# A change to a kernel

A Trainium2 kernel in raw Bass. Each change is traced through the code before it is run; then its result is given, and at the end why.

## The inputs

The reference program's inputs, by name, type and shape:

~~~text
x: float32 [8, 256, 512]
ctx_2048: float32 [8, 256, 512]
L0_xattn_Wh: float32 [4, 128, 128]
L0_xattn_wg_w: float32 [512, 512]
L0_xattn_wo_w: float32 [512, 512]
L0_xattn_gn_gamma: float32 [512]
L0_xattn_gn_beta: float32 [512]
L0_ffn_w1: float32 [1408, 512]
L0_ffn_w2: float32 [512, 1408]
L0_ffn_w3: float32 [1408, 512]
L1_xattn_Wi: float32 [1536, 16]
L1_xattn_bi: float32 [16]
L1_xattn_Wf: float32 [1536, 16]
L1_xattn_bf: float32 [16]
L1_xattn_ln_scale: float32 [512]
L1_ffn_norm_w: float32 [512]
L1_ffn_gate_w: float32 [32, 512]
L1_ffn_w13: float32 [32, 512, 512]
L1_ffn_w2: float32 [32, 256, 512]
L1_ffn_shared_gate_w: float32 [512, 256]
L1_ffn_shared_up_w: float32 [512, 256]
L1_ffn_shared_down_w: float32 [256, 512]
~~~

## The kernel

This version passes the check below. Parts that the changes do not touch are left out, as marked.

~~~python
from contextlib import ExitStack, contextmanager
import numpy as np
import concourse.bass as bass
from concourse import mybir
ALU = mybir.AluOpType
ACT = mybir.ActivationFunctionType
AX = mybir.AxisListType
F32 = mybir.dt.float32
F32R = mybir.dt.float32r
BF16 = mybir.dt.bfloat16
I32 = mybir.dt.int32
U32 = mybir.dt.uint32
ds = bass.ds
P = 128
B, S, D = 8, 256, 512
KD = D // P
CB = S // P
T = B * S
NT = T // P
LN_EPS = 1e-5
# ... lines 21 to 27 left out
NH = 16
DH = D // NH
HG = P // DH
NG = NH // HG
M_EPS = 1e-6
MASKED = -1e30
NE, TOPK, FI = 32, 4, 256
# ... lines 35 to 39 left out
class Steps:
    def __init__(self, eng, sem):
        self.eng, self.sem, self.n, self.base = eng, sem, 0, 0
    def did(self, ins):
        ins.then_inc(self.sem, 1)
        self.n += 1
    def settle(self):
        self.eng.wait_ge(self.sem, self.base + self.n)
    def then(self, ins):
        self.did(ins)
        self.settle()
    @contextmanager
    def loop(self, lo, hi, per):
        before = self.n
# ... lines 54 to 71 left out
    before = (r[:, None] < r[None, :]).astype(np.float32)
# ... lines 73 to 78 left out
def program(nc, a, out, upto=99):
    with ExitStack() as top:
        held = [ExitStack(), []]
        def sem(name):
            held[1].append(held[0].enter_context(nc.semaphore(name)))
            return held[1][-1]
# ... lines 85 to 97 left out
        def psum(st, name, shape, dt=F32):
            return st.enter_context(nc.psum_tensor(name, shape, dt))
        def sbuf(st, name, shape, dt=F32):
            return st.enter_context(nc.sbuf_tensor(name, shape, dt))
        x = sbuf(top, "x_res", [P, NT, D])
        ident = sbuf(top, "ident", [P, P])
        powers = sbuf(top, "powers", [P, 2])
# ... lines 105 to 112 left out
        with ExitStack() as st:
# ... lines 114 to 116 left out
            with ExitStack() as sr:
                retention(nc, sr, sem, sbuf, psum, a, x, x_rows, ctx_rows, ident, powers, tern, w_mean, raw, kt_d, vc_d, upto)
            if upto >= 2:
                bit_ffn(nc, st, sem, sbuf, psum, a, x, ident, powers, tern, w_mean, early)
        clear_semaphores()
        if upto >= 3:
            tail = Tail(front, sbuf)
            rows = Rows(nc, front, sem, sbuf)
            with ExitStack() as st:
                mlstm(nc, st, sem, sbuf, psum, scratch_dram, a, x, ident, powers, early, tail, rows, kt_d, vc_d, upto)
        if upto >= 4:
            with ExitStack() as st:
                experts(nc, st, sem, sbuf, psum, scratch_dram, y_d, a, x, ident, powers, early[2], early[3], tail, rows, out)
# ... lines 130 to 137 left out
class Norm:
    def __init__(self, nc, st, sem, sbuf, name, lanes):
        self.nc = nc
        self.st6 = sbuf(st, f"{name}_st6", [P, lanes, 6])
        self.mv = sbuf(st, f"{name}_mv", [P, lanes, 2])
        self.ve = sbuf(st, f"{name}_ve", [P, lanes])
        self.rstd = sbuf(st, f"{name}_rstd", [P, lanes])
        self.var_ready = sem(f"{name}_var_ready")
        self.rstd_ready = sem(f"{name}_rstd_ready")
    def stats(self, steps, sources, eps):
        for c, src in enumerate(sources):
            steps.did(self.nc.vector.bn_stats(self.st6[:, c, :], src))
        steps.settle()
        self.nc.vector.tensor_copy(self.ve[:, 0:1], self.st6[:, 0, 0:1])
        for c in range(len(sources)):
            steps.did(self.nc.vector.bn_aggr(self.mv[:, c, :], self.st6[:, c, :]))
        steps.settle()
        self.nc.vector.tensor_scalar(self.ve[:, 0:len(sources)], self.mv[:, 0:len(sources), 1], eps, None,
                                     ALU.add).then_inc(self.var_ready, 1)
    def power(self, pool, powers, n, lanes):
        pool.wait_ge(self.var_ready, n)
        self.nc.gpsimd.tensor_tensor(self.rstd[:, 0:lanes], self.ve[:, 0:lanes],
                                     powers[:, 0:1].to_broadcast([P, lanes]), ALU.pow).then_inc(self.rstd_ready, 1)
def retention(nc, st, sem, sbuf, psum, a, x, x_rows, ctx_rows, ident, powers, tern, w_mean, raw, kt_d, vc_d, upto):
# ... lines 162 to 175 left out
    def abs_sum(act, j, src):
        act.wait_ge(raw_in[j], 16)
        nc.scalar.activation(tern[names[j]][:], src[:], ACT.Abs, accum_out=rsum[:, j:j + 1]).then_inc(abs_done, 1)
    def mean(pool, steps, j):
# ... lines 180 to 183 left out
        nc.gpsimd.tensor_tensor(wrec[:, j:j + 1], m, powers[:, 1:2], ALU.pow).then_inc(mean_ready, 1)
# ... lines 185 to 202 left out
    with ExitStack() as sa:
# ... lines 204 to 211 left out
        xn = sbuf(sa, "xn", [P, CB, D])
# ... lines 213 to 217 left out
        norm = Norm(nc, sa, sem, sbuf, "ln0", CB)
# ... lines 219 to 263 left out
        def _(pool):
            steps = Steps(pool, pool_step)
            nc.gpsimd.memset(zeros[:], 0.0).then_inc(fill_done, 1)
            nc.gpsimd.memset(powers[:, 0:1], -0.5).then_inc(fill_done, 1)
            nc.gpsimd.memset(powers[:, 1:2], -1.0).then_inc(fill_done, 1)
# ... lines 269 to 277 left out
        def _(dve):
            steps = Steps(dve, dve_step)
            def normalise(b, i, u):
# ... lines 281 to 283 left out
                dve.wait_ge(norm.rstd_ready, b + 1)
                for c in range(CB):
                    nc.vector.tensor_scalar(xn[:, c, :], x[:, ds(CB * b + c, 1), :], norm.mv[:, c, 0:1],
                                            norm.rstd[:, c:c + 1], ALU.subtract, ALU.mult).then_inc(xn_ready, 1)
# ... lines 288 to 413 left out
    with ExitStack() as sb_:
# ... lines 415 to 424 left out
        norm = Norm(nc, sb_, sem, sbuf, "gn", CB)
# ... lines 426 to 441 left out
        def _(pool):
# ... lines 443 to 445 left out
            nc.gpsimd.tensor_tensor(wrec[:, 1:3], w_mean[:, 1:3], powers[:, 1:2].to_broadcast([P, 2]),
                                    ALU.pow).then_inc(mean_ready, 1)
# ... lines 448 to 511 left out
        def _(dve):
            steps = Steps(dve, dve_step)
            def normalise(b, between=None):
# ... lines 515 to 518 left out
                dve.wait_ge(norm.rstd_ready, b + 1)
                for c in range(CB):
                    nc.vector.tensor_scalar(y[:, c, :], o_bank[c][:], norm.mv[:, c, 0:1], norm.rstd[:, c:c + 1],
# ... lines 522 to 563 left out
def bit_ffn(nc, st, sem, sbuf, psum, a, x, ident, powers, tern, w_mean, early):
# ... lines 565 to 568 left out
    xn = sbuf(st, "f_xn", [P, D])
# ... lines 570 to 595 left out
    norm = Norm(nc, st, sem, sbuf, "ln1", 1)
# ... lines 597 to 630 left out
    def _(sp):
        wraw, bias, lns, future = early
        for k, n in enumerate(("Wi", "Wf")):
            sp.dma_start(wraw[:, :, k * NH:(k + 1) * NH],
                         a["L1_xattn_" + n].rearrange("(k p) n -> p k n", p=P)).then_inc(early_in, 16)
        for k, n in enumerate(("bi", "bf")):
            sp.dma_start(bias[k * NH:(k + 1) * NH, :],
# ... lines 638 to 643 left out
    def _(pool):
# ... lines 645 to 647 left out
        def scales(t, par):
            pool.wait_ge(xs_ready, t + 1)
            after(pool, u_used, t - 1)
            nc.gpsimd.tensor_tensor(d13[:, par], deq[:, par:par + 1].to_broadcast([P, 2]), w_mean[:, 0:2],
                                    ALU.mult).then_inc(d_ready, 1)
        def moments(t):
            norm.power(pool, powers, t + 1, 1)
            after(pool, xn_ready, t)
            nc.gpsimd.tensor_tensor(nmean[:], norm.mv[:, 0, 0:1], minus[:], ALU.mult).then_inc(nmean_ready, 1)
            pool.wait_ge(norm.rstd_ready, t + 1)
            pool.wait_ge(nmean_ready, t + 1)
            nc.gpsimd.tensor_tensor(nmr[:], nmean[:], norm.rstd[:, 0:1], ALU.mult).then_inc(nmr_ready, 1)
# ... lines 660 to 729 left out
    def _(act):
        def normal(t):
            act.wait_ge(nmr_ready, t + 1)
            after(act, xq_ready, t)
            nc.scalar.activation(xn[:], x[:, ds(t, 1), :].rearrange("p o d -> p (o d)"), ACT.Identity,
                                 bias=nmr[:], scale=norm.rstd[:, 0:1]).then_inc(xn_ready, 1)
        def grid_x(t):
            act.wait_ge(xs_ready, t + 1)
            act.wait_ge(xn_ready, t + 1)
            nc.scalar.activation(xn[:], xn[:], ACT.Identity, bias=round_up[:], scale=scl[:]).then_inc(xa_ready, 1)
# ... lines 740 to 789 left out
    def _(dve):
        steps = Steps(dve, dve_step)
        nc.vector.tensor_copy(identb[:], ident[:]).then_inc(idb_ready, 1)
        def spread(src, bigs, step, scale, ready):
            steps.then(nc.vector.tensor_reduce(bigs[:], src[:], AX.X, ALU.max, apply_absolute_value=True))
            steps.then(nc.vector.tensor_scalar(step, bigs[:], Q_EPS, 1.0 / 127.0, ALU.max, ALU.mult))
            nc.vector.reciprocal(scale[:], step).then_inc(ready, 1)
        def integers(dst, src, done):
            nc.vector.tensor_scalar(dst[:], src[:], ROUND, 127.0, ALU.subtract, ALU.min).then_inc(done, 1)
        def moments(t):
            after(dve, xn_ready, t)
            norm.stats(steps, [x[:, ds(t, 1), :]], LN_EPS)
        def spread_x(t, par):
# ... lines 803 to 805 left out
            spread(xn, big, deq[:, par:par + 1], scl, xs_ready)
        def integers_x(t):
            dve.wait_ge(xa_ready, t + 1)
            after(dve, xqt_ps, t)
            integers(xq, xn, xq_ready)
# ... lines 811 to 827 left out
        def tile(t, par):
            inner = not isinstance(t, int)
            if inner or t >= 2:
                steps.settle()
# ... lines 832 to 858 left out
        steps.settle()
# ... lines 860 to 862 left out
class Tail:
    W = DH + 1
    def __init__(self, st, sbuf):
        n = CB * NH
        self.all = sbuf(st, "tail", [P, 4096])
# ... lines 868 to 871 left out
        heads = lambda v: v.rearrange("p (c h e) -> p c h e", c=CB, h=NH)
        columns = lambda v: v.rearrange("p (c h) -> p c h", c=CB)
        self.raw, self.h, self.sq = heads(take(n * self.W)), heads(take(n * DH)), heads(take(n * DH))
        self.nrm, self.nrm2, self.var, self.rs, self.floor = (columns(take(n)) for _ in range(5))
        self.last_h = self.sq
        self.last_nrm, self.last_nrm2, self.last_var, self.last_rs = (columns(take(n)) for _ in range(4))
        self.gw = take(D)[0:NE]
class Rows:
    def __init__(self, nc, st, sem, sbuf):
        self.both = sbuf(st, "e_rows", [P, 4 * CB * D])
# ... lines 882 to 891 stand in the diff
    W = DH + 1
    WIDE = 3
    negm_d = scratch_dram("negm_d", [BH, S])
# ... lines 895 to 897 left out
    xn = sbuf(st, "m_xn", [P, CB, D])
    aq = rows.both[:, 0:2 * KD * S].rearrange("p (u k n) -> p u k n", u=2, k=KD)
    ak = rows.both[:, 2 * KD * S:].rearrange("p (u k n) -> p u k n", u=2, k=KD)
    gts = sbuf(st, "m_gts", [2 * NH, B, S])
# ... lines 902 to 907 left out
    nm = sbuf(st, "h_negm", [P, 2, NH, 3, P])
    gst = sbuf(st, "h_g", [P, 2, CB, NH])
    va = sbuf(st, "h_v", [P, 2, CB, NH + WIDE - 1, W])
    dm = sbuf(st, "h_d", [P, 2, HG, 3, P])
    cm = sbuf(st, "h_c", [P, 2, HG, 3 * P])
    hr = [sbuf(st, "h_raw", [P, CB, NH, W])[:], tail.raw]
    hb = tail.h
    sq, nrm, nrm2, var, rs = tail.sq, tail.nrm, tail.nrm2, tail.var, tail.rs
# ... lines 916 to 918 left out
    gbank = [t[:].rearrange("p c h w -> p (c h w)")[0:2 * NH, 0:S] for t in pvb]
# ... lines 920 to 925 left out
    q_stored = [sem(f"m_q_stored{u}") for u in range(2)]
# ... lines 927 to 934 left out
    (fills, dve_step, g_staged, v_staged, masked, d_ready, qk_ps, c_ready, pv_ps, h_sb, h_read, scaled,
     sq_ready, var_ready, rs_ready, factor_ready, pool_step) = (
        sem("h_" + n) for n in ("fills", "dve_step", "g_staged", "v_staged", "masked", "d_ready", "qk_ps",
                                "c_ready", "pv_ps", "h_sb", "h_read", "scaled", "sq_ready",
                                "var_ready", "rs_ready", "factor_ready", "pool_step"))
    block = st.enter_context(nc.Block())
    OPEN = 2
    HF = NH // 2
# ... lines 943 to 952 left out
    def part(n):
        return slice(BB * NH * n, BB * NH * (n + 1))
    @block.sync
    def _(sp):
# ... lines 957 to 959 left out
        def store_q(b):
            sp.wait_ge(xt_sb, 2 * b + 2)
            sp.dma_start(qt_d[b:b + 1].rearrange("b p n -> p (b n)"),
                         aq[:, b % 2].rearrange("p k n -> p (k n)")).then_inc(q_stored[b % 2], 16)
        def gate_rows(b):
            sp.wait_ge(g_sb, b + 1)
            for k, dst in enumerate((ig, fg)):
                sp.dma_start(dst[NH * b:NH * (b + 1), :], gts[NH * k:NH * (k + 1), b, :]).then_inc(rows_in[b // BB], 16)
# ... lines 968 to 973 left out
        def decay_rows(b, u, lo, hi):
            sp.dma_start(nm[:, u, lo:hi, 0:2, :].rearrange("p h c s -> p h (c s)"),
                         negm_d[ds(b * NH + lo, hi - lo), :].rearrange("(o h) s -> o h s", o=1)
# ... lines 977 to 987 left out
        for b in range(B - 1):
# ... lines 989 to 993 left out
            if b == 5:
                store_negm(0)
                sp.wait_ge(q_stored[0], 16)
# ... lines 997 to 1001 left out
        decay_rows(0, 0, HF, NH)
# ... lines 1003 to 1006 left out
        for u in range(2):
            sp.wait_ge(q_stored[u], 16 * (B // 2))
# ... lines 1009 to 1019 left out
        sp.dma_start(rows.nw[:], a["L1_ffn_norm_w"].rearrange("(o d) -> o d", o=1).partition_broadcast(P)
                     .rearrange("p o d -> p (o d)")).then_inc(rows.e_in, 16)
        sp.dma_start(tail.gw, a["L1_ffn_gate_w"]).then_inc(rows.e_in, 16)
    @block.gpsimd
    def _(pool):
        for b in range(B):
            norms[b % 2].power(pool, powers, b // 2 + 1, CB)
        steps = Steps(pool, pool_step)
        nc.gpsimd.memset(va[:], 1.0).then_inc(fills, 1)
        def weigh(b, u):
            pool.wait_ge(h_sb, NG * b + NG)
            nc.gpsimd.tensor_tensor(hb, hr[u][:, :, :, 0:DH],
                                    lns[:].rearrange("p (h e) -> p h e", e=DH).unsqueeze(1).to_broadcast([P, CB, NH, DH]),
                                    ALU.mult).then_inc(scaled, 1)
        def finish(b, u):
            weigh(b, u)
            pool.wait_ge(var_ready, OPEN + b + 1)
            nc.gpsimd.tensor_tensor(rs.rearrange("p c h -> p (c h)"), var.rearrange("p c h -> p (c h)"),
                                    powers[:, 0:1].to_broadcast([P, CB * NH]), ALU.pow).then_inc(rs_ready, 1)
            pool.wait_ge(rs_ready, OPEN + b + 1)
            nc.gpsimd.tensor_tensor(rs, rs, nrm, ALU.mult).then_inc(factor_ready, 1)
            pool.wait_ge(factor_ready, OPEN + b + 1)
            pool.wait_ge(scaled, OPEN + b + 1)
            steps.then(nc.gpsimd.tensor_tensor(hb, hb, rs.unsqueeze(3).to_broadcast([P, CB, NH, DH]), ALU.mult))
            mine = x[:, ds(CB * b, CB), :]
            steps.then(nc.gpsimd.tensor_tensor(mine, mine, hb.rearrange("p c h e -> p c (h e)"), ALU.add))
        for opened in (rs_ready, factor_ready, scaled):
            pool.sem_inc(opened, OPEN)
# ... lines 1048 to 1058 stand in the diff
        def queries(b):
            u = b % 2
            if b >= 2:
                act.wait_ge(q_stored[u], 16 * (b // 2))
# ... lines 1063 to 1078 left out
        def stage_g(b, m, u):
            after(act, c_ready, 2 * NG * (b - 1))
            nc.scalar.copy(gst[:, u], g_t[:, :, ds(b * NH, NH)]).then_inc(g_staged, 1)
        def stage_v(b, m, u):
            act.wait_ge(v_ld[u], 16 * m + 16)
            nc.scalar.copy(va[:, u, :, 0:NH, 0:DH], cx[:, u].rearrange("p c (h e) -> p c h e", e=DH)).then_inc(v_staged, 1)
# ... lines 1085 to 1095 left out
        def take(b, k, u):
            if k == 0:
                act.wait_ge(h_read, OPEN + b - 1)
                act.wait_ge(scaled, OPEN + b - 1)
            act.wait_ge(pv_ps, NG * b + k + 1)
            nc.scalar.copy(hr[u][:, :, HG * k:HG * (k + 1), :], pvb[k % 2][:, :, 0:HG, :]).then_inc(h_sb, 1)
        def square(b, u):
            act.wait_ge(h_sb, NG * b + NG)
            act.wait_ge(var_ready, OPEN + b)
            act.wait_ge(factor_ready, OPEN + b)
            nc.scalar.activation(nrm, hr[u][:, :, :, DH], ACT.Abs).then_inc(h_read, 1)
            nc.scalar.activation(sq, hr[u][:, :, :, 0:DH], ACT.Square).then_inc(sq_ready, 1)
        def batch(b, m, u, first=False, final=False):
            for k in range(NG):
                if k < NG - 1:
                    decays(b, k + 1, u)
                elif not final:
# ... lines 1113 to 1124 left out
            if not final:
# ... lines 1126 to 1135 left out
        stage_g(0, 0, 0)
        decays(0, 0, 0)
        gates(B - 1)
# ... lines 1139 to 1148 stand in the diff
        def turn(b):
            u = b % 2
            for c in range(CB):
# ... lines 1152 to 1154 left out
                for k in range(KD):
                    last = nc.tensor.transpose(qk[:, 2 * u + c, k * P:(k + 1) * P], xn[:, c, k * P:(k + 1) * P], ident[:])
# ... lines 1157 to 1179 left out
        def spread_rows():
# ... lines 1181 to 1183 left out
            for j in range(HG):
                last = nc.tensor.matmul(opening[:, j], ident[r, j:j + 1].to_broadcast([BH // 2, P]), negm[r, :], start=True, stop=True)
            last.then_inc(spread, 1)
        def scores(b, k, u):
            n = NG * b + k
            for j in range(HG):
                if j % HH == 0:
                    after(pe, c_ready, 2 * n - 1 + j // HH)
                r = slice(DH * j, DH * (j + 1))
# ... lines 1193 to 1235 left out
    def _(dve):
        gate_steps = Steps(dve, g_step)
        def moments(b):
            norms[b % 2].stats(a_steps, [x[:, CB * b + c, :] for c in range(CB)], LN_EPS)
        def normalise(b):
            norm = norms[b % 2]
            dve.wait_ge(norm.rstd_ready, b // 2 + 1)
            for c in range(CB):
                if b:
                    dve.wait_ge(xt_ps, 2 * (b - 1) + c + 1)
                nc.vector.tensor_scalar(xn[:, c, :], x[:, CB * b + c, :], norm.mv[:, c, 0:1],
                                        norm.rstd[:, c:c + 1], ALU.subtract, ALU.mult).then_inc(xn_ready, 1)
# ... lines 1248 to 1260 left out
        def floor_columns():
            nc.vector.tensor_scalar(floor_t, tg[:, 1], M_EPS, None, ALU.add).then_inc(t_sb, 1)
        steps = Steps(dve, dve_step)
        def mask(m, k, u):
            heads = slice(HG * k, HG * (k + 1))
            dve.wait_ge(rows_ld[u][k // 2], 16 * m + 16)
            nc.vector.tensor_tensor(nm[:, u, heads, 0::2, :], nm[:, u, heads, 0:2, :],
                                    later.unsqueeze(1).unsqueeze(1).to_broadcast([P, HG, 2, P]),
                                    ALU.add).then_inc(masked, 1)
        def first_mask():
            dve.wait_ge(spread, 1)
            nc.vector.tensor_copy(nm[:, 0, 0:HG, 1, :], opening[:, :, P:S])
            nc.vector.tensor_tensor(nm[:, 0, 0:HG, 0::2, :], opening.rearrange("p h (c s) -> p h c s", s=P),
                                    future[:].unsqueeze(1).unsqueeze(1).to_broadcast([P, HG, 2, P]),
                                    ALU.add).then_inc(masked, 1)
        def weigh(b, k):
# ... lines 1277 to 1279 left out
            for f in range(2):
                heads = slice(HH * f, HH * (f + 1))
                dve.wait_ge(qk_ps, 2 * n + f + 1)
                nc.vector.scalar_tensor_tensor(cm[:, k % 2, heads], qk[:, heads, 0:3 * P], float(DH) ** -0.5,
                                               dm[:, k % 2, heads].rearrange("p j c n -> p j (c n)"),
                                               ALU.mult, ALU.mult).then_inc(c_ready, 1)
        def norms_of(b):
            dve.wait_ge(h_read, OPEN + b + 1)
            steps.then(nc.vector.scalar_tensor_tensor(nrm, nrm, M_EPS, floor_t[:, :, ds(b * NH, NH)], ALU.add, ALU.max))
            steps.then(nc.vector.reciprocal(nrm, nrm))
        def variance(b):
            dve.wait_ge(sq_ready, b + 1)
            dve.wait_ge(rs_ready, OPEN + b)
            steps.did(nc.vector.tensor_reduce(var, sq, AX.X, ALU.add))
        def scale(b):
            steps.then(nc.vector.tensor_tensor(nrm2, nrm, nrm, ALU.mult))
            steps.then(nc.vector.scalar_tensor_tensor(var, var, 1.0 / DH, nrm2, ALU.mult, ALU.mult))
            nc.vector.tensor_scalar(var, var, M_EPS, None, ALU.add).then_inc(var_ready, 1)
        def first_rows():
            dve.wait_ge(g_ps, B)
            dve.wait_ge(q_stored[0], 16 * (B // 2))
            dve.wait_ge(rows.norm.rstd_ready, 1)
            for c in range(CB):
# ... lines 1303 to 1308 stand in the diff
                if k < NG - 2:
                    mask(m, k + 2, u)
                elif not final:
                    mask(m + u, k + 2 - NG, 1 - u)
                if k == 1 and not first:
                    norms_of(b - 1)
                if k == 2 and not first:
# ... lines 1316 to 1324 stand in the diff
                    gate_scan(1)
            if first:
                gate_columns(1)
# ... lines 1328 to 1343 left out
        dve.sem_inc(h_read, OPEN)
        dve.sem_inc(var_ready, OPEN)
        first_mask()
        mask(0, 1, 0)
# ... lines 1348 to 1364 stand in the diff
    route = lists[:, 0:2 * ROUTES].rearrange("p (n m) -> p n m", n=2)
    unit_tile, unit_col = (lists[:, j * ROUTES:(j + 1) * ROUTES] for j in (2, 3))
    at = [0]
    def dead_rows(size):
        at[0] += size
        return rows.both[:, at[0] - size:at[0]]
# ... lines 1371 to 1387 left out
            out=xg[q][s], out_offset=None, in_=r_d, in_offset=bass.IndirectOffsetOnAxis(ap=ix[q][:, s:s + 1], axis=0),
            bounds_check=T - 1, oob_is_err=False).then_inc(got[q][s], 16)
    def load_w2(eng, e, u):
# ... lines 1391 to 1399 stand in the diff
        gwt = sbuf(sr, "gate_wt", [P, KD, NE])
# ... lines 1401 to 1407 stand in the diff
        last_sq = gated[:].rearrange("p u f (a e) -> p (u f a) e", e=DH).rearrange("p (c h) e -> p c h e", c=CB)
        cst = sbuf(sr, "rt_cst", [P, C_ALL - C_BEF])
        beforeb = sbuf(sr, "rt_before", [P, P], BF16)
# ... lines 1411 to 1433 left out
        ohs = tail.all[:].bitcast(BF16).rearrange("p (q k c n) -> p q k c n", q=DEEP, k=TOPK, c=2)
# ... lines 1435 to 1464 left out
        zero_row = sbuf(sr, "rt_zero_row", [NE, D])
# ... lines 1466 to 1469 left out
        w_in, gwt_ps, gwt_sb, r_ps, rt_sb, l_ps, l_sb, g_ps, u_ps, sil_ready, av_ready, d_ps, added = (
            sem("e_" + n) for n in ("w_in", "gwt_ps", "gwt_sb", "r_ps", "rt_sb", "l_ps", "l_sb", "g_ps", "u_ps",
# ... lines 1472 to 1477 left out
        lost_ready, lost_ps, fills, w_ready, tab_ps, turn_ps, token_ready, turned_ready, same_ps, pos_taken = (
            sem("rt_" + n) for n in ("lost_ready", "lost_ps", "fills", "w_ready", "tab_ps", "turn_ps", "token_ready",
                                     "turned_ready", "same_ps", "pos_taken"))
        rest_out, rows_out, wts_out = sem("rt_rest_out"), sem("rt_rows_out"), sem("rt_wts_out")
        t_sq, t_var, t_scaled, t_rs, t_done, sixth = (
            sem("t_" + n) for n in ("sq", "var", "scaled", "rs", "done", "sixth"))
# ... lines 1484 to 1487 left out
        def _(sp):
# ... lines 1489 to 1493 left out
            for b in range(B):
                if b == 3:
                    sp.wait_ge(fills, 3)
                    for s in range(2):
                        sp.dma_start(y_d[s][T + P:, :], zero_row[:]).then_inc(rest_out, 16)
                sp.wait_ge(xl_ready, b + 1)
                sp.dma_start(token_rows(y_d[1], b), xl[:, b % 2]).then_inc(xl_out[b % 2], 16)
                sp.wait_ge(r_ready, b + 1)
# ... lines 1502 to 1518 left out
            for u in range(2):
                sp.wait_ge(xl_out[u], 16 * (B // 2))
        @block.gpsimd
# ... lines 1522 to 1531 stand in the diff
                                        ALU.mult).then_inc(t_scaled, 1)
            def tail_power(c):
                pool.wait_ge(t_var, 1)
                nc.gpsimd.tensor_tensor(tail.last_rs[:, c], tail.last_var[:, c], powers[:, 0:1].to_broadcast([P, NH]),
                                        ALU.pow).then_inc(t_rs, 1)
# ... lines 1537 to 1559 stand in the diff
            pool.wait_ge(r_ps, B)
            for u in range(2):
                pool.wait_ge(xl_out[u], 16 * (B // 2))
                pool.wait_ge(r_out[u], 16 * (B // 2))
            for q in range(2):
                for s in range(2):
                    nc.gpsimd.memset(xg[q][s], 0.0).then_inc(fills, 1)
            pool.wait_ge(fills, 7)
            pool.wait_ge(rows_out, 1)
            for q in range(2):
                pool.wait_ge(ix_ready, q + 1)
                pool.sem_inc(ticks, 1)
                for s in range(2):
# ... lines 1573 to 1584 stand in the diff
                    last = nc.scalar.copy(rt[:, :, S * b + c * P:S * b + (c + 1) * P],
                                          tbank[c][:].rearrange("p (k n) -> p k n", n=P))
                last.then_inc(rt_sb, 1)
            def silu(b):
# ... lines 1589 to 1592 left out
            def hot(t):
                q = t % DEEP
                act.wait_ge(hi_ready, t + 1)
                if t >= DEEP:
                    act.wait_ge(hot_used, t - DEEP + 1)
                nc.scalar.activation(ohs[:, q, :, 0, :], ohhi[:, t % HI_DEEP], ACT.Copy, scale=unit[:, 0:1])
# ... lines 1599 to 1606 stand in the diff
                if b == 2:
                    silu(0)
                if b == 4:
# ... lines 1610 to 1631 left out
        def _(pe):
# ... lines 1633 to 1635 left out
            pe.wait_ge(fills, 2)
            nc.tensor.matmul(tab[:].rearrange("p n m -> p (n m)"), zerob[:, 0:P], zerob[:], start=True, stop=False,
                             skip_group_check=True)
            def turn(b):
                pe.wait_ge(r_ready, b + 1)
# ... lines 1641 to 1750 left out
        def _(dve):
            steps = Steps(dve, dve_step)
            def tail_variance():
                own = tail.raw[:, :, :, DH]
                steps.then(nc.vector.scalar_tensor_tensor(tail.last_nrm, own, -1.0, own, ALU.mult, ALU.max))
                steps.then(nc.vector.scalar_tensor_tensor(tail.last_nrm, tail.last_nrm, M_EPS, tail.floor, ALU.add, ALU.max))
                steps.then(nc.vector.reciprocal(tail.last_nrm, tail.last_nrm))
                dve.wait_ge(t_sq, 1)
                steps.did(nc.vector.tensor_reduce(tail.last_var, last_sq, AX.X, ALU.add))
                steps.then(nc.vector.tensor_tensor(tail.last_nrm2, tail.last_nrm, tail.last_nrm, ALU.mult))
                steps.then(nc.vector.scalar_tensor_tensor(tail.last_var, tail.last_var, 1.0 / DH, tail.last_nrm2, ALU.mult, ALU.mult))
                nc.vector.tensor_scalar(tail.last_var, tail.last_var, M_EPS, None, ALU.add).then_inc(t_var, 1)
            def tail_add():
                dve.wait_ge(t_scaled, 1)
                dve.wait_ge(t_rs, CB)
                steps.then(nc.vector.tensor_tensor(tail.last_rs, tail.last_rs, tail.last_nrm, ALU.mult))
                steps.then(nc.vector.tensor_tensor(tail.last_h, tail.last_h, tail.last_rs.unsqueeze(3).to_broadcast([P, CB, NH, DH]), ALU.mult))
                last = x[:, CB * (B - 1):CB * B, :]
# ... lines 1769 to 1775 stand in the diff
                    dve.wait_ge(xl_out[b % 2], 16 * (b // 2))
                for c in range(CB):
# ... lines 1778 to 1793 stand in the diff
                dve.wait_ge(l_ps, b + 1)
                nc.vector.tensor_copy(logits[:, CB * b:CB * (b + 1), :],
                                      lbank[:, 0:CB * NE].rearrange("p (c n) -> p c n", n=NE)).then_inc(l_sb, 1)
# ... lines 1797 to 1808 left out
            for b in range(B):
                if b:
                    rows_of(b)
                if b + 1 < B:
                    normal(b + 1)
                if b == 0:
# ... lines 1815 to 1827 stand in the diff
                    tail_variance()
                if b == 3:
                    middle(0)
# ... lines 1831 to 1841 left out
            steps.settle()
# ... lines 1843 to 1848 left out
            steps.settle()
            for t in range(NT - CB, NT):
                steps.did(nc.vector.max_index(i8[:, t, :], m8[:, t, :], logits[:, t, :]))
            nc.vector.tensor_tensor(ex[:], logits[:], m8[:, :, 0:1].to_broadcast([P, NT, NE]),
                                    ALU.subtract).then_inc(ex_in, 1)
            steps.settle()
            steps.then(nc.vector.tensor_copy(ef[:], i8[:, :, 0:TOPK]))
            for k in range(TOPK):
                steps.did(nc.vector.tensor_tensor(oh[:, k], iota[:, 0:NE].unsqueeze(1).to_broadcast([P, NT, NE]),
                                                  ef[:, :, k:k + 1].to_broadcast([P, NT, NE]), ALU.is_equal))
            middle(2)
            steps.settle()
# ... lines 1861 to 1869 left out
            steps.then(nc.vector.reciprocal(es[:], es[:]))
            steps.did(nc.vector.memset(weights[:, :, NE:], 1.0))
            steps.then(nc.vector.tensor_tensor(weights[:, :, 0:NE], ex[:], es[:].unsqueeze(2).to_broadcast([P, NT, NE]), ALU.mult))
# ... lines 1873 to 1902 left out
            steps.did(nc.vector.tensor_copy(utile_w[:, 3], wcol[:].to_broadcast([P, P])))
# ... lines 1904 to 1906 left out
            steps.did(nc.vector.tensor_copy(utile_w[:, 0], first[:].to_broadcast([P, P])))
            steps.did(nc.vector.tensor_copy(utile_w[:, 2], spare[:].to_broadcast([P, P])))
            steps.did(nc.vector.tensor_scalar(unit2[:], unit[:], float(ROUTES), None, ALU.add))
            steps.then(nc.vector.tensor_copy(utile_w[:, 1], utile[:].to_broadcast([P, P])))
# ... lines 1911 to 1913 left out
            steps.then(nc.vector.scalar_tensor_tensor(pos[:], starts[:].unsqueeze(1).to_broadcast([P, NT, NE]), float(P),
# ... lines 1915 to 1919 left out
            for k0 in range(0, TOPK, 2):
                for k in range(k0, k0 + 2):
                    steps.did(nc.vector.tensor_tensor(prod[:, k - k0], oh[:, k], pos[:], ALU.mult))
                steps.settle()
                for k in range(k0, k0 + 2):
                    steps.did(nc.vector.tensor_reduce(pk[:, :, k], prod[:, k - k0], AX.X, ALU.add))
                steps.settle()
# ... lines 1927 to 1974 left out
            nc.vector.tensor_copy(final_row[:], turn_bank[:, P - 1:P].to_broadcast([P, P])).then_inc(turned_ready, 1)
# ... lines 1976 to 1983 left out
    with ExitStack() as se:
# ... lines 1985 to 1991 left out
        eo = [[tail.all[:, D * (2 * q + s):D * (2 * q + s + 1)] for s in range(2)] for q in range(2)]
# ... lines 1993 to 1997 left out
        EARLY = 6
# ... lines 1999 to 2004 left out
        slot_lo = tail.all[:, 5 * D:5 * D + 2 * P].rearrange("p (s m) -> p s m", s=2)
# ... lines 2006 to 2010 left out
        final = tail.all[:, 4 * D:5 * D]
        final_rows = [tail.all[0:NE, D * (6 + h):D * (7 + h)] for h in range(2)]
        four = tail.all[0:NE, 5 * D + 2 * P:5 * D + 3 * P].rearrange("p (g e) -> p g e", g=4)
# ... lines 2014 to 2024 left out
        OPEN = 2
# ... lines 2026 to 2035 left out
        def _(pool):
# ... lines 2037 to 2042 left out
            def scatter(r, q, s):
# ... lines 2044 to 2047 left out
                pool.wait_ge(eo_sb, OPEN + 2 * r + s + 1)
# ... lines 2049 to 2099 left out
        def _(pe):
# ... lines 2101 to 2115 left out
            def turn_act(i, s):
                pe.wait_ge(av_ready, OPEN + 2 * i + s + 1)
# ... lines 2118 to 2120 left out
            def down(i, s, e, between=None):
# ... lines 2122 to 2125 left out
                pe.wait_ge(eo_sb, OPEN + 2 * i + s - 1)
# ... lines 2127 to 2135 left out
            for opened in (xt_ps, at_ps, eo_ps):
                pe.sem_inc(opened, OPEN)
# ... lines 2138 to 2163 left out
            def add_slots(c, s):
                for t in range(c * R, (c + 1) * R):
                    rows = hot_early[:, t, :] if s == 0 and t < EARLY else hot[s][:, t, :]
                    nc.tensor.matmul(tile_of(t), rows, eop[s][0], start=s == 0, stop=False)
                    nc.tensor.matmul(tile_of(t), rows, eop[s][1], start=False, stop=False)
            def add_lost(c):
                for t in range(c * R, (c + 1) * R):
                    g = t % 4 * NE
                    last = nc.tensor.matmul(tile_of(t), lost_t[g:g + NE, t // 4, :], final[g:g + NE, :],
# ... lines 2173 to 2203 left out
        def _(act):
            def turned(i, q, s, first=False):
                j = 2 * i + s
                act.wait_ge(xt_ps, OPEN + j + 1)
                if not first:
                    act.wait_ge(av_ready, OPEN + j - 1)
                nc.scalar.copy(rw[:, s:s + 1], xg[q][s][:, ds(D + column_of(act, j), 1)]).then_inc(rw_ready, 1)
                nc.scalar.copy(xt[s][0][:], xbank[s].rearrange("p (k n) -> p k n", n=P)).then_inc(xt_hi, 1)
            def silu(i, s):
                act.wait_ge(h_ps, 2 * i + s + 1)
                act.wait_ge(av_ready, OPEN + 2 * i + s - 1)
                nc.scalar.activation(gs[s], hbank[s][:, 0:FI], ACT.Silu).then_inc(gs_ready, 1)
            def turned_act(i, s):
                act.wait_ge(at_ps, OPEN + 2 * i + s + 1)
                act.wait_ge(eo_ps, OPEN + 2 * i + s - 1)
# ... lines 2219 to 2225 left out
            act.sem_inc(eo_sb, OPEN)
# ... lines 2227 to 2231 left out
            def round_of(i, q, more=True, before=None):
# ... lines 2233 to 2240 left out
                for s in range(2):
                    act.wait_ge(eo_ps, OPEN + 2 * i + s + 1)
# ... lines 2243 to 2257 left out
        def _(dve):
# ... lines 2259 to 2276 left out
            def at_first_unit(j, code):
                with dve.If(code < (NE - 2) * STRIDE):
                    with dve.If(code % STRIDE == 0):
                        dve.wait_ge(eo_ps, OPEN + j - 1)
                        split(code // STRIDE + 2)
            def gated(i, s):
                dve.wait_ge(gs_ready, 2 * i + s + 1)
                dve.wait_ge(at_ps, OPEN + 2 * i + s - 1)
# ... lines 2285 to 2336 left out
            dve.sem_inc(av_ready, OPEN)
# ... lines 2338 to 2362 left out
            nc.vector.tensor_copy(final, last_bank).then_inc(final_ready, 1)
# ... lines 2364 to 2386 left out
~~~

## The check

Each version is built for the chip and then run in the instruction-level simulator with its race detector on. The run must end, and the outputs must be finite and agree with the reference within bounds. A version can fail by a data race, a semaphore race, a deadlock, NaN or inf, wrong values, a read of memory that it has not written, or a refusal by the build. The simulator fills memory that was never written with NaN and refuses most reads of bytes that still belong to an earlier tile.

## Change 1, to the kernel above

~~~diff
--- before.py
+++ after.py
@@ -882,10 +882,25 @@
         self.xl, self.r = (self.both[:, 2 * CB * D * j:2 * CB * D * (j + 1)].rearrange("p (u c d) -> p u c d", u=2, c=CB)
                            for j in range(2))
         self.nw = sbuf(st, "norm_w", [P, D])
-        self.ms, self.me, self.rr = (sbuf(st, "e_" + n, [P, CB]) for n in ("ms", "me", "rr"))
+        self.nc = nc
+        self.inverse = sbuf(st, "e_inverse", [P, CB])
+        self.me, self.rr = (sbuf(st, "e_" + n, [P, 2, CB]) for n in ("me", "rr"))
         self.norm = Norm(nc, st, sem, sbuf, "ln3", CB)
-        self.e_in, self.xl_ready, self.ms_ready, self.me_ready, self.rr_ready, self.r_ready = (
-            sem("e_" + n) for n in ("in", "xl_ready", "ms_ready", "me_ready", "rr_ready", "r_ready"))
+        self.e_in, self.xl_ready, self.me_ready, self.rr_ready, self.r_ready = (
+            sem("e_" + n) for n in ("in", "xl_ready", "me_ready", "rr_ready", "r_ready"))
+    def stats(self, dve, steps, b, sources):
+        self.norm.stats(steps, sources, LN_EPS)
+        dve.wait_ge(self.norm.var_ready, b + 1)
+        steps.then(self.nc.vector.reciprocal(self.inverse[:], self.norm.ve[:]))
+        for c in range(CB):
+            last = self.nc.vector.tensor_scalar(self.me[:, b % 2, c:c + 1], self.inverse[:, c:c + 1], self.norm.mv[:, c, 1:2], M_EPS,
+                                                ALU.mult, ALU.add)
+        last.then_inc(self.me_ready, 1)
+    def powers_of(self, pool, powers, b):
+        self.norm.power(pool, powers, b + 1, CB)
+        pool.wait_ge(self.me_ready, b + 1)
+        self.nc.gpsimd.tensor_tensor(self.rr[:, b % 2], self.me[:, b % 2], powers[:, 0:1].to_broadcast([P, CB]),
+                                     ALU.pow).then_inc(self.rr_ready, 1)
 def mlstm(nc, st, sem, sbuf, psum, scratch_dram, a, x, ident, powers, early, tail, rows, kt_d, vc_d, upto):
     BH = B * NH
     BB = B // 2
@@ -1048,11 +1063,11 @@
         with steps.loop(0, B // 2 - 1, 4) as i:
             for u in range(2):
                 finish(2 * i + u, u)
-        rows.norm.power(pool, powers, 1, CB)
+        rows.powers_of(pool, powers, 0)
         weigh(B - 2, 0)
-        pool.wait_ge(rows.me_ready, 1)
-        nc.gpsimd.tensor_tensor(rows.rr[:], rows.me[:], powers[:, 0:1].to_broadcast([P, CB]), ALU.pow).then_inc(rows.rr_ready, 1)
-        rows.norm.power(pool, powers, 2, CB)
+        pool.wait_ge(var_ready, OPEN + B - 1)
+        nc.gpsimd.tensor_tensor(rs[:, 0], var[:, 0], powers[:, 0:1].to_broadcast([P, NH]), ALU.pow).then_inc(rs_ready, 1)
+        rows.powers_of(pool, powers, 1)
     @block.scalar
     def _(act):
         steps = Steps(act, soft_step)
@@ -1139,10 +1154,6 @@
         act.wait_ge(fills, 1)
         stage_v(0, 0, 0)
         batches(act.Fori, lambda *v: batch(*v, first=True), batch, lambda *v: batch(*v, final=True))
-        act.wait_ge(rows.xl_ready, 1)
-        for c in range(CB):
-            nc.scalar.activation(xn[:, c, :], rows.xl[:, 0, c, :], ACT.Square,
-                                 accum_out=rows.ms[:, c:c + 1]).then_inc(rows.ms_ready, 1)
         take(B - 1, NG - 1, 1)
     @block.tensor
     def _(pe):
@@ -1303,6 +1314,14 @@
                 last = nc.vector.tensor_scalar(rows.xl[:, 0, c, :], x[:, c, :], rows.norm.mv[:, c, 0:1],
                                                rows.norm.rstd[:, c:c + 1], ALU.subtract, ALU.mult)
             last.then_inc(rows.xl_ready, 1)
+            dve.wait_ge(rows.xl_ready, 1)
+            dve.wait_ge(rows.rr_ready, 1)
+            dve.wait_ge(rows.e_in, 32)
+            dve.wait_ge(q_stored[1], 16 * (B // 2))
+            for c in range(CB):
+                last = nc.vector.scalar_tensor_tensor(rows.r[:, 0, c, :], rows.xl[:, 0, c, :], rows.rr[:, 0, c:c + 1], rows.nw[:],
+                                                      ALU.mult, ALU.mult)
+            last.then_inc(rows.r_ready, 1)
         def batch(b, m, u, first=False, final=False):
             for k in range(NG):
                 weigh(b, k)
@@ -1316,9 +1335,7 @@
                     variance(b - 1)
                 if final and k == 1:
                     dve.wait_ge(pool_step, 2)
-                    rows.norm.stats(steps, [x[:, c, :] for c in range(CB)], LN_EPS)
-                if final and k == 3:
-                    first_rows()
+                    rows.stats(dve, steps, 0, [x[:, c, :] for c in range(CB)])
                 if k == 3 and not first:
                     scale(b - 1)
                 if first and k == 2:
@@ -1348,17 +1365,9 @@
         batches(lambda lo, hi: steps.loop(lo, hi, 10), lambda *v: batch(*v, first=True), batch,
                 lambda *v: batch(*v, final=True))
         nc.vector.tensor_copy(tail.floor, floor_t[:, :, (B - 1) * NH:B * NH])
+        first_rows()
         dve.wait_ge(pool_step, 4)
-        rows.norm.stats(steps, [x[:, CB + c, :] for c in range(CB)], LN_EPS)
-        dve.wait_ge(rows.ms_ready, CB)
-        nc.vector.tensor_scalar(rows.me[:], rows.ms[:], 1.0 / D, M_EPS, ALU.mult, ALU.add).then_inc(rows.me_ready, 1)
-        dve.wait_ge(rows.rr_ready, 1)
-        dve.wait_ge(rows.e_in, 32)
-        dve.wait_ge(q_stored[1], 16 * (B // 2))
-        for c in range(CB):
-            last = nc.vector.scalar_tensor_tensor(rows.r[:, 0, c, :], rows.xl[:, 0, c, :], rows.rr[:, c:c + 1], rows.nw[:],
-                                                  ALU.mult, ALU.mult)
-        last.then_inc(rows.r_ready, 1)
+        rows.stats(dve, steps, 1, [x[:, CB + c, :] for c in range(CB)])
 def experts(nc, st, sem, sbuf, psum, scratch_dram, y_d, a, x, ident, powers, lns, count_row, tail, rows, out):
     r_d = scratch_dram("r_d", [T, D + NE + 1])
     lists = rows.nw[:].bitcast(I32)
@@ -1391,9 +1400,8 @@
         eng.dma_start(w2[:, u], a["L1_ffn_w2"][ds(e, 1)].rearrange("e (k p) f -> p (e k) f", p=P)).then_inc(w2_in[u], 16)
     with ExitStack() as sr:
         logits = sbuf(sr, "logits", [P, NT, NE])
-        xl, r, nw, ms, me, rr = rows.xl, rows.r, rows.nw, rows.ms, rows.me, rows.rr
-        norm, e_in, xl_ready, ms_ready, me_ready, rr_ready, r_ready = (
-            rows.norm, rows.e_in, rows.xl_ready, rows.ms_ready, rows.me_ready, rows.rr_ready, rows.r_ready)
+        xl, r, nw, rr, norm = rows.xl, rows.r, rows.nw, rows.rr, rows.norm
+        xl_ready, rr_ready, r_ready = rows.xl_ready, rows.rr_ready, rows.r_ready
         lost = sbuf(sr, "rt_lost", [P, NT, NE])
         prod = sbuf(sr, "rt_prod", [P, 2, NT, NE])
         gw = tail.gw
@@ -1401,7 +1409,6 @@
         sg = sbuf(sr, "sh_gate", [P, KD, FI])
         su = sbuf(sr, "sh_up", [P, KD, FI])
         sd = sbuf(sr, "sh_down", [P, KI, D])
-        sq = prod[:, 0].rearrange("p t e -> p (t e)")
         rt = sbuf(sr, "e_rt", [P, KD, T])
         gsil = sbuf(sr, "e_gsil", [P, KI, S])
         gated = sbuf(sr, "e_av", [P, 2, KI, S])
@@ -1522,10 +1529,6 @@
         def _(pool):
             nc.gpsimd.memset(onesb[:], 1.0).then_inc(fills, 1)
             nc.gpsimd.memset(zerob[:], 0.0).then_inc(fills, 1)
-            nc.gpsimd.memset(zero_row[:], 0.0).then_inc(fills, 1)
-            def mean_square(b):
-                pool.wait_ge(me_ready, b + 1)
-                nc.gpsimd.tensor_tensor(rr[:], me[:], powers[:, 0:1].to_broadcast([P, CB]), ALU.pow).then_inc(rr_ready, 1)
             def tail_scale():
                 nc.gpsimd.tensor_tensor(tail.last_h, tail.raw[:, :, :, 0:DH],
                                         lns[:].rearrange("p (h e) -> p h e", e=DH).unsqueeze(1).to_broadcast([P, CB, NH, DH]),
@@ -1537,23 +1540,24 @@
             six = Steps(pool, sixth)
             def sixth_power(c):
                 six.did(nc.gpsimd.tensor_tensor(tail.rs[:, c], tail.var[:, c], powers[:, 0:1].to_broadcast([P, NH]), ALU.pow))
+            def sixth_product():
+                six.settle()
+                six.then(nc.gpsimd.tensor_tensor(tail.rs, tail.rs, tail.nrm, ALU.mult))
+                six.did(nc.gpsimd.tensor_tensor(tail.h, tail.h, tail.rs.unsqueeze(3).to_broadcast([P, CB, NH, DH]), ALU.mult))
             def sixth_sum():
                 six.settle()
-                six.then(nc.gpsimd.tensor_tensor(tail.rs, tail.rs, tail.nrm, ALU.mult))
-                six.then(nc.gpsimd.tensor_tensor(tail.h, tail.h, tail.rs.unsqueeze(3).to_broadcast([P, CB, NH, DH]), ALU.mult))
                 mine = x[:, CB * (B - 2):CB * (B - 1), :]
                 six.did(nc.gpsimd.tensor_tensor(mine, mine, tail.h.rearrange("p c h e -> p c (h e)"), ALU.add))
-            for b in range(B):
-                if b:
-                    mean_square(b)
-                if b + 2 < B:
-                    norm.power(pool, powers, b + 3, CB)
-                if b < 2:
-                    sixth_power(b)
+            sixth_power(1)
+            for b in range(B - 2):
+                rows.powers_of(pool, powers, b + 2)
+                if b == 0:
+                    sixth_product()
                 if b == 1:
+                    sixth_sum()
+                    nc.gpsimd.memset(zero_row[:], 0.0).then_inc(fills, 1)
+                if b == 2:
                     tail_scale()
-                if b == 2:
-                    sixth_sum()
                 if b in (3, 4):
                     tail_power(b - 3)
             pool.wait_ge(r_ready, B)
@@ -1573,12 +1577,6 @@
                     gather(pool, q, s)
         @block.scalar
         def _(act):
-            def squares(b):
-                act.wait_ge(xl_ready, b + 1)
-                for c in range(CB):
-                    if b or c:
-                        act.wait_ge(ms_ready, CB * b + c)
-                    nc.scalar.activation(sq, xl[:, b % 2, c, :], ACT.Square, accum_out=ms[:, c:c + 1]).then_inc(ms_ready, 1)
             def turned(b):
                 act.wait_ge(r_ps, b + 1)
                 for c in range(CB):
@@ -1599,8 +1597,6 @@
                 nc.scalar.activation(ohs[:, q, :, 1, :], ohhi[:, t % HI_DEEP], ACT.Copy,
                                      scale=float(t - NT)).then_inc(hot_ready, 1)
             for b in range(B):
-                if b + 1 < B:
-                    squares(b + 1)
                 turned(b)
                 if b == 0:
                     nc.scalar.activation(last_sq, tail.raw[:, :, :, 0:DH], ACT.Square).then_inc(t_sq, 1)
@@ -1769,7 +1765,7 @@
                 nc.vector.tensor_tensor(last, last, tail.last_h.rearrange("p c h e -> p c (h e)"), ALU.add).then_inc(t_done, 1)
                 dve.wait_ge(t_done, 1)
             def moments(b):
-                norm.stats(steps, [x[:, CB * b + c, :] for c in range(CB)], LN_EPS)
+                rows.stats(dve, steps, b, [x[:, CB * b + c, :] for c in range(CB)])
             def normal(b):
                 dve.wait_ge(norm.rstd_ready, b + 1)
                 if b >= 2:
@@ -1778,16 +1774,13 @@
                     last = nc.vector.tensor_scalar(xl[:, b % 2, c, :], x[:, CB * b + c, :], norm.mv[:, c, 0:1],
                                                    norm.rstd[:, c:c + 1], ALU.subtract, ALU.mult)
                 last.then_inc(xl_ready, 1)
-            def mean_square(b):
-                dve.wait_ge(ms_ready, CB * b + CB)
-                nc.vector.tensor_scalar(me[:], ms[:], 1.0 / D, M_EPS, ALU.mult, ALU.add).then_inc(me_ready, 1)
             def rows_of(b):
                 dve.wait_ge(rr_ready, b + 1)
                 if b >= 2:
                     dve.wait_ge(r_out[b % 2], 16 * (b // 2))
                     dve.wait_ge(r_ps, b - 1)
                 for c in range(CB):
-                    last = nc.vector.scalar_tensor_tensor(r[:, b % 2, c, :], xl[:, b % 2, c, :], rr[:, c:c + 1], nw[:],
+                    last = nc.vector.scalar_tensor_tensor(r[:, b % 2, c, :], xl[:, b % 2, c, :], rr[:, b % 2, c:c + 1], nw[:],
                                                           ALU.mult, ALU.mult)
                 last.then_inc(r_ready, 1)
             def take(b):
@@ -1815,13 +1808,11 @@
                     dve.wait_ge(gwt_ps, 1)
                     nc.vector.tensor_copy(gwt[:], lbank[:, 0:KD * NE].rearrange("p (k n) -> p k n", n=NE)).then_inc(gwt_sb, 1)
                 if b == 4:
-                    dve.wait_ge(sixth, 5)
+                    dve.wait_ge(sixth, 4)
                 if b == 5:
                     tail_add()
                 if b + 2 < B:
                     moments(b + 2)
-                if b + 1 < B:
-                    mean_square(b + 1)
                 if b:
                     take(b - 1)
                 if b == 1:
~~~

### Trace

1. The hunks, in order.
- Rows: `ms`/`ms_ready` go. `inverse` [P, CB] comes, `me` and `rr` become [P, 2, CB], and methods `stats` and `powers_of` are added.
- mlstm Pool end: `powers_of(0)`, `weigh(B - 2, 0)`, a new power on `rs[:, 0]`, then `powers_of(1)`.
- mlstm Act end: the two Square passes into `xn` and their `xl_ready` wait go.
- mlstm DVE: `first_rows` also writes `r[:, 0]` and moves behind the batches. `rows.stats` replaces `rows.norm.stats`.
- experts head: names `ms, me, e_in, ms_ready, me_ready, sq` go.
- experts Pool: the `zero_row` memset moves to b == 1. The sixth batch is split into power, product and sum, and the loop runs B-2 trips.
- experts Act: `squares` goes.
- experts DVE: `moments` calls `rows.stats`, `mean_square` goes, `rr[:, b % 2]` is read, and the `sixth` wait becomes 4.

2. Value of `me`. Previously it was mean(xl²) + M_EPS. Now it is var · 1/(var + LN_EPS) + M_EPS. As xl = (x - mean) · (var + eps)^-0.5, its mean square is var/(var + eps). The two agree up to rounding, with lane c of `inverse` paired with lane c of `mv`.

3. Operands. `reciprocal(self.inverse[:], self.norm.ve[:])` is [P, 2] to [P, 2]. The `tensor_scalar` takes a [P, 1] fp32 pointer `mv[:, c, 1:2]` and an immediate, both legal on the Vector engine. The Pool power on `me[:, b % 2]` is [P, 2], and on `rs[:, 0]` it is [P, NH] with an equal broadcast, all SBUF. Rows grow from 24 to 40 bytes of payload per partition, too little to sum.

4. Read-after-write inside `stats`. The add into `ve` increments `var_ready`, and `dve.wait_ge(self.norm.var_ready, b + 1)` covers it. `steps.then` covers `inverse`, and `mv` was settled. Lane 0 of `me` carries no increment, but lane 1 is behind it on a strict FIFO engine and signals. `xl_ready` is signalled the same way.

5. Step counts. The extra `steps.then` runs only outside `steps.loop(lo, hi, 10)`. A middle batch has norms_of 2, variance 1, scale 2, so 5 per batch and 10 per pair. The constant stands.

6. mlstm Pool, by numbers. `var_ready` starts at OPEN = 2, and scale(0..6) adds 7, giving 9 = OPEN + B - 1. So the new wait is met by scale(6) in the final batch at k == 3. `powers_of(0)` needs `rows.norm.var_ready` 1 and `me_ready` 1, both from final k == 1. `weigh(6)` needs h_sb 28, independent of it. `first_rows` needs rr_ready 1, already given. `powers_of(1)` follows `rows.stats(.., 1)`, which follows `first_rows`. There is no cycle.

7. Does the early write of `rs[:, 0]` clobber a reader? finish(5) used `rs` in a product under `steps.then`, so it is complete. `rs_ready` becomes OPEN + 7, while the last waiter, variance(6), needs OPEN + 6 = 8 from finish(5). Closed.

8. `first_rows` memory. xl[:, 0] is `both` 0:1024, which is aq slot 0. r[:, 0] is 2048:3072, which is ak slot 0. The waits g_ps B, q_stored[0] 64, q_stored[1] 64, e_in 32 (two DMAs) and rstd_ready 1 all precede the writes, and both writes now come later than before or at the same place. `xl_ready` 1 guards the same-engine read of xl.

9. Reuse of `ve`, `me`, `rstd`, `rr` in experts. At DVE trip b the order is rows_of(b), normal(b+1), moments(b+2).
- `ve`: power(b+1) read it, and normal(b+1) waited `rstd_ready` b+2.
- `me[:, b % 2]`: `powers_of(b)` read it, and rows_of(b) waited rr_ready b+1. For b = 0 that wait is in `first_rows`.
- `rr[:, b % 2]`: Pool's `powers_of(b+2)` waits me_ready b+3, from a DVE instruction behind rows_of(b).
- `rstd` is protected the same way through var_ready b+3, behind normal(b+1).
Trips 0, 1 and 5 (moments(7)) all fit. Two slots suffice.

10. Does rows_of(b) see a finished xl? The old chain xl_ready, squares, ms_ready, me_ready, rr_ready implied normal(b) was complete. The new rr_ready b+1 comes from stats(b), issued before normal(b), so that cover is gone. The Trainium skill's VectorE page says that a same-engine read-after-write is not safe merely by the DRAIN. For b = 1..6, trip b-1 runs moments(b+1) behind normal(b), and its `steps.settle()` waits for bn_stats queued later on the FIFO, so normal(b) has completed.

11. For b = 7, trip 6 runs normal(7), no moments, and take(5). Trip 7's rows_of(7) waits rr_ready 8 (stats(7), trip 5), r_out[1] 48 (row 5) and r_ps 6. None of these covers normal(7). Cover must come from take(5) or another trip-6 piece. `take` copies logits with `then_inc(l_sb, 1)`, and the lines after it (1797 to 1808) are left out. The tail's printed lines run `max_index` for only `range(NT - CB, NT)`, so earlier tiles' maxima and indices may be taken inside the loop. If so, they read logits just copied, and would need a DVE wait on l_sb or a settle behind normal(7). The printed lines show no race for certain, but this remains the weak place.

12. Sixth batch. `sixth_power(1)` makes sixth 1, the product settles 1 then makes 2 and 3, and the sum settles 3 and makes 4. DVE waits 4 at b == 4, before moments(6). `rs[:, 0]` from the mlstm block lies ahead of `sixth_power(1)` on Pool, whose completion `six.settle()` awaits. `rs` is elementwise, so each core reads its own partitions. `tail.var` is as before.

13. Pool against DVE in experts. Pool trips 0..5 need stats 2..7, from DVE trips 0..5. DVE trip 4 needs sixth 4 (Pool trip 1). DVE trip 5 needs t_scaled (Pool trip 2) and t_rs 2 (Pool trip 4, after stats(6) from DVE trip 4). moments(7) then feeds Pool trip 5. No cycle. t_var comes from `tail_variance` at b == 1.

14. `fills`. The order onesb, zerob, zero_row is kept. PE waits 2. SP waits 3 at its b == 3, and Pool reaches the memset after stats(3), from DVE trip 1, which needs only SP rows of b = 0. The final wait stays 3 + 4 = 7.

15. Removed waits and names. Act loses only its own squares. `prod` no longer has an Act writer. `gw` was loaded under e_in 32, awaited by DVE in the previous block. Whether an omitted line still names `e_in` or `sq` cannot be seen.

16. Weighing. Counts, slots and formulas close. The riskiest access is rows_of(7) reading xl written by normal(7). Up to b = 6 it is closed by `steps.settle()` in moments. At b = 7 it rests on the wait that in-loop top-k work would need. If that is missing, a data race on xl would be first. The forecast is a pass, with that reservation.

Verdict before the run: it passes the check (chance of passing: 71 in 100).

### Result

The version failed with a data race.

~~~text
RaceCondition: Single-core race (core 0)
READ(e_rows) without proper synchronization with prior op WRITE(e_rows) which is DVE instruction #845, but this READ is only synchronized with DVE instructions through #841.
Prior Instruction I-5604 : DVE TensorScalarPtr wait:S[e_xl_out1]>=48 out=[dt.float32@e_rows_set+1024:[[4096, 128], [1, 512]]] in=[dt.float32@x_res_set+7168:[[8192, 128], [1, 512]], dt.float32@ln3_mv_set:[[4, 128], [1, 1]], dt.float32@ln3_rstd_set:[[2, 128], [1, 1]]] op0=AluOpType.subtract reverse0=False op1=AluOpType.mult reverse1=False apply_transpose=False is_tensor_scalar_addr=False is_scalar_tensor_tensor=False is_tensor_tensor_scan=False negate_second_output=False 
Current Instruction I-5611 : DVE TensorScalarPtr wait:S[e_r_ps]>=6 out=[dt.float32@e_rows_set+3072:[[4096, 128], [1, 512]]] in=[dt.float32@e_rows_set+1024:[[4096, 128], [1, 512]], dt.float32@e_rr_set+2:[[4, 128], [1, 1]], dt.float32@norm_w_set:[[512, 128], [1, 512]]] op0=AluOpType.mult reverse0=False op1=AluOpType.mult reverse1=False apply_transpose=False is_tensor_scalar_addr=False is_scalar_tensor_tensor=True is_tensor_tensor_scan=False negate_second_output=False 
~~~

## Trying a fix

Step 11 found it. The write, I-5604, waits `e_xl_out1` 48: normal(7), lane 0, #845. The read, I-5611, waits `e_r_ps` 6: rows_of(7), covered only through #841. Removing `mean_square` and `squares` cut the chain; `rows_of` must wait `xl_ready` itself, as `first_rows` does.

~~~diff
--- before.py
+++ after.py
@@ -1776,4 +1776,5 @@
                 last.then_inc(xl_ready, 1)
             def rows_of(b):
+                dve.wait_ge(xl_ready, b + 1)
                 dve.wait_ge(rr_ready, b + 1)
                 if b >= 2:
~~~

`first_rows` brings `xl_ready` to 1 and each normal(b) to b + 1, always issued ahead of rows_of(b), so the wait can end. Its signal from lane 1 also covers lane 0 on the FIFO engine. The next increment, from normal(b + 1), comes behind the wait, so no semaphore race arises. No memory or other count changes. A second fault hidden behind this late race, in the routing tail or the expert block, is the remaining risk. Chance of passing: 90 in 100.

The patched version passed the check.

The pass confirms that this pair was the fault and that no other fault showed behind it; the patched version was not run on a chip. The patch cures the fault and keeps the whole change. For b = 1 to 6 the `steps.settle()` in `moments` already gave the order, so the wait adds a needed one for b = 7 alone.

## Why change 1 failed

The deciding rule, in the message and on the Trainium skill's VectorE page, is that program order on one engine does not order a read after a write. Before the change, `normal(7)` was covered through Act and Pool: `squares` waited for `xl_ready`, and `ms_ready`, `me_ready` and `rr_ready` carried that on to `rows_of(7)`.

On a chip harm is unlikely (not run). The Trainium skill's VectorE page measured that one intervening DVE op removes staleness, and the lane-1 write of `normal(7)` stands between. That is a measurement, not a guarantee.

The trace in hindsight. Step 11 reached the exact pair and went wrong in its weighing. It found that "None of these covers normal(7)", then assumed top-k work inside the loop that "would need a DVE wait on l_sb or a settle behind normal(7)". Step 16 forecast a pass on that assumed wait, which the message refutes.

The printed code pointed the other way. In `first_rows` the change adds `dve.wait_ge(rows.xl_ready, 1)` before the same kind of read, but the edited `rows_of` opens with only `dve.wait_ge(rr_ready, b + 1)`. No `moments` stands between the last `normal` and its reader, because `if b + 2 < B` is false in trip 6. That was already so before the change, but then `mean_square(b + 1)` waited on `ms_ready` in that trip.

Step 10's account of b = 1 to 6 agrees with the message, which names only b = 7. The recounts of steps 3, 5, 6, 12 and 14 hold. Step 8 has a false part that did no harm: the write of `r[:, 0]` now comes earlier than before, ahead of `dve.wait_ge(pool_step, 4)` and the second `stats`, and the waits on `e_in` and `q_stored[1]` precede only that write, not the write of `xl[:, 0]`. Each write still has the waits that its old place printed for its memory.

To carry over. When a change removes a chain of waits that also proved a same-engine write complete, check every reader of that write for an explicit drain or another wait that proves it: on the write itself, on a compute instruction behind it on that engine, or on a chain through another engine. Trace the last trips separately, where conditional work that had settled the engine is skipped.
